# Hand-synchronised Bass kernel for two fused cross-attention layers: five engine programs, a setup phase for keys, values and weights, and a pipelined loop over 16 row blocks

A Trainium2 kernel in raw Bass, reviewed for correctness before it was run.

## The reference

~~~python
import numpy as np
import jax
import jax.numpy as jnp
def _softmax(x, axis=-1):
    return jax.nn.softmax(x, axis=axis)
def _gelu(x):
    return jax.nn.gelu(x, approximate=True)
def _silu(x):
    return jax.nn.silu(x)
def _sigmoid(x):
    return jax.nn.sigmoid(x)
def _layernorm(x, axis=-1, eps=1e-05):
    m = jnp.mean(x, axis=axis, keepdims=True)
    v = jnp.var(x, axis=axis, keepdims=True)
    return (x - m) / jnp.sqrt(v + eps)
def _scatter_add(tgt, idx, src, axis=0):
    return tgt.at[idx].add(src)
def _segment_sum(src, seg, n):
    return jax.ops.segment_sum(src, seg, n)
kernel_name = 'mk_xattn_seq_d2_seqx_r2_0ebb34'
def setup_inputs(seed: int=0):
    np.random.seed(seed)
    _w = jnp.asarray
    def _rec_inputs():
        import jax
        import jax.numpy as jnp
        _rk = jax.random.key(seed)
        x = -0.0002928 + 1 * jax.random.normal(jax.random.fold_in(_rk, 1), (4, 2048, 512), jnp.float32)
        _lenS = 2048 - jax.random.randint(jax.random.fold_in(_rk, 7), (4,), 0, max(1, 2048 // 4) + 1, jnp.int32)
        _lenS2 = 77 - jax.random.randint(jax.random.fold_in(_rk, 8), (4,), 0, max(1, 77 // 4) + 1, jnp.int32)
        _ctx_1024P = jax.random.normal(jax.random.fold_in(_rk, 11), (4, 16, 512), jnp.float32)
        _ctx_1024c = jax.random.dirichlet(jax.random.fold_in(_rk, 511), 0.3 * jnp.ones((16,), jnp.float32), (4, 77))
        _ctx_1024t = jnp.einsum('bsk,bkd->bsd', _ctx_1024c, _ctx_1024P)
        _ctx_1024t = _ctx_1024t * jax.lax.rsqrt(jnp.mean(jnp.square(_ctx_1024t)) + 1e-12) * 0.953939
        ctx_1024 = -1.39393e-06 + 0.999914 * (_ctx_1024t + 0.3 * jax.random.normal(jax.random.fold_in(_rk, 611), (4, 77, 512), jnp.float32))
        return (x, ctx_1024)
    x, ctx_1024 = _rec_inputs()
    def _L0_xattn_setup():
        import jax, jax.numpy as jnp
        import numpy as np
        D = 512
        L = 512
        H = 16
        B, T, N = (2, 1024, 1024)
        def layernorm(x, gamma, beta, eps=1e-05):
            mu = jnp.mean(x, axis=-1, keepdims=True)
            var = jnp.var(x, axis=-1, keepdims=True)
            return (x - mu) * jax.lax.rsqrt(var + eps) * gamma + beta
        key = jax.random.key(seed)
        ks = jax.random.split(key, 5)
        x = jax.random.normal(ks[0], (B, T, D), dtype=jnp.float32)
        xf = jax.random.normal(ks[1], (B, N, L), dtype=jnp.float32)
        Wq = jax.random.normal(ks[2], (D, D), dtype=jnp.float32) / np.sqrt(D)
        Wk = jax.random.normal(ks[3], (L, D), dtype=jnp.float32) / np.sqrt(L)
        Wv = jax.random.normal(ks[4], (L, D), dtype=jnp.float32) / np.sqrt(L)
        gamma_x = jnp.ones((D,), jnp.float32)
        beta_x = jnp.zeros((D,), jnp.float32)
        gamma_f = jnp.ones((L,), jnp.float32)
        beta_f = jnp.zeros((L,), jnp.float32)
        return {'x': x, 'xf': xf, 'Wq': Wq, 'Wk': Wk, 'Wv': Wv, 'gamma_x': gamma_x, 'beta_x': beta_x, 'gamma_f': gamma_f, 'beta_f': beta_f}
    _L0_xattn_all = _L0_xattn_setup()
    _L0_xattn_in = {k: v for k, v in _L0_xattn_all.items() if k in ('Wq', 'Wk', 'Wv', 'gamma_x', 'beta_x', 'gamma_f', 'beta_f')}
    del _L0_xattn_all
    def _L1_xattn_setup():
        import jax, jax.numpy as jnp
        import numpy as np
        D_MODEL = 512
        N_HEADS = 16
        D_K = D_MODEL // N_HEADS
        LN_EPS = 1e-05
        def _attention(query, key_value, W_qkv, b_qkv, W_o, b_o, ln_gamma, ln_beta):
            B, Sq, _ = query.shape
            Skv = key_value.shape[1]
            Wq, Wk, Wv = (W_qkv[:D_MODEL], W_qkv[D_MODEL:2 * D_MODEL], W_qkv[2 * D_MODEL:])
            bq, bk, bv = (b_qkv[:D_MODEL], b_qkv[D_MODEL:2 * D_MODEL], b_qkv[2 * D_MODEL:])
            Q = (query @ Wq.T + bq).reshape(B, Sq, N_HEADS, D_K).transpose(0, 2, 1, 3)
            K = (key_value @ Wk.T + bk).reshape(B, Skv, N_HEADS, D_K).transpose(0, 2, 1, 3)
            V = (key_value @ Wv.T + bv).reshape(B, Skv, N_HEADS, D_K).transpose(0, 2, 1, 3)
            scores = jnp.einsum('bhqd,bhkd->bhqk', Q.astype(jnp.float32), K.astype(jnp.float32))
            scores = scores / np.sqrt(D_K)
            attn = jax.nn.softmax(scores, axis=-1)
            context = jnp.einsum('bhqk,bhkd->bhqd', attn, V.astype(jnp.float32)).astype(query.dtype)
            context = context.transpose(0, 2, 1, 3).reshape(B, Sq, D_MODEL)
            output = context @ W_o.T + b_o
            x = output + query
            mu = jnp.mean(x, axis=-1, keepdims=True)
            var = jnp.mean(jnp.square(x - mu), axis=-1, keepdims=True)
            return (x - mu) / jnp.sqrt(var + LN_EPS) * ln_gamma + ln_beta
        key = jax.random.key(seed)
        ks = jax.random.split(key, 8)
        B, Sq, Skv = (2, 1024, 1024)
        scale = 1.0 / np.sqrt(D_MODEL)
        return {'query': jax.random.normal(ks[0], (B, Sq, D_MODEL), dtype=jnp.float32), 'key_value': jax.random.normal(ks[1], (B, Skv, D_MODEL), dtype=jnp.float32), 'W_qkv': jax.random.normal(ks[2], (3 * D_MODEL, D_MODEL), dtype=jnp.float32) * scale, 'b_qkv': jax.random.normal(ks[3], (3 * D_MODEL,), dtype=jnp.float32) * 0.01, 'W_o': jax.random.normal(ks[4], (D_MODEL, D_MODEL), dtype=jnp.float32) * scale, 'b_o': jax.random.normal(ks[5], (D_MODEL,), dtype=jnp.float32) * 0.01, 'ln_gamma': jnp.ones((D_MODEL,), dtype=jnp.float32), 'ln_beta': jnp.zeros((D_MODEL,), dtype=jnp.float32)}
    _L1_xattn_all = _L1_xattn_setup()
    _L1_xattn_in = {k: v for k, v in _L1_xattn_all.items() if k in ('W_qkv', 'b_qkv', 'W_o', 'b_o', 'ln_gamma', 'ln_beta')}
    del _L1_xattn_all
    return {'x': x, 'ctx_1024': ctx_1024, 'L0_xattn_Wq': _L0_xattn_in['Wq'], 'L0_xattn_Wk': _L0_xattn_in['Wk'], 'L0_xattn_Wv': _L0_xattn_in['Wv'], 'L0_xattn_gamma_x': _L0_xattn_in['gamma_x'], 'L0_xattn_beta_x': _L0_xattn_in['beta_x'], 'L0_xattn_gamma_f': _L0_xattn_in['gamma_f'], 'L0_xattn_beta_f': _L0_xattn_in['beta_f'], 'L1_xattn_W_qkv': _L1_xattn_in['W_qkv'], 'L1_xattn_b_qkv': _L1_xattn_in['b_qkv'], 'L1_xattn_W_o': _L1_xattn_in['W_o'], 'L1_xattn_b_o': _L1_xattn_in['b_o'], 'L1_xattn_ln_gamma': _L1_xattn_in['ln_gamma'], 'L1_xattn_ln_beta': _L1_xattn_in['ln_beta']}
def reference(x, ctx_1024, L0_xattn_Wq, L0_xattn_Wk, L0_xattn_Wv, L0_xattn_gamma_x, L0_xattn_beta_x, L0_xattn_gamma_f, L0_xattn_beta_f, L1_xattn_W_qkv, L1_xattn_b_qkv, L1_xattn_W_o, L1_xattn_b_o, L1_xattn_ln_gamma, L1_xattn_ln_beta):
    import jax
    import jax.numpy as jnp
    def _L0_xattn_ref(x, xf, Wq, Wk, Wv, gamma_x, beta_x, gamma_f, beta_f):
        import jax, jax.numpy as jnp
        import numpy as np
        D = 512
        L = 512
        H = 16
        B, T, N = (2, 1024, 1024)
        def layernorm(x, gamma, beta, eps=1e-05):
            mu = jnp.mean(x, axis=-1, keepdims=True)
            var = jnp.var(x, axis=-1, keepdims=True)
            return (x - mu) * jax.lax.rsqrt(var + eps) * gamma + beta
        Bb, Tt, Dd = x.shape
        Nn = xf.shape[1]
        hd = Dd // H
        scale = 1.0 / np.sqrt(hd).astype(np.float32)
        xn = layernorm(x, gamma_x, beta_x)
        fn = layernorm(xf, gamma_f, beta_f)
        q = (xn @ Wq).reshape(Bb, Tt, H, hd)
        k = (fn @ Wk).reshape(Bb, Nn, H, hd)
        v = (fn @ Wv).reshape(Bb, Nn, H, hd)
        attn = jnp.einsum('bthd,bnhd->btnh', q, k) * scale
        w = jax.nn.softmax(attn, axis=2)
        y = jnp.einsum('btnh,bnhd->bthd', w, v).reshape(Bb, Tt, Dd)
        return x + y
    def _L1_xattn_ref(query, key_value, W_qkv, b_qkv, W_o, b_o, ln_gamma, ln_beta):
        import jax, jax.numpy as jnp
        import numpy as np
        D_MODEL = 512
        N_HEADS = 16
        D_K = D_MODEL // N_HEADS
        LN_EPS = 1e-05
        def _attention(query, key_value, W_qkv, b_qkv, W_o, b_o, ln_gamma, ln_beta):
            B, Sq, _ = query.shape
            Skv = key_value.shape[1]
            Wq, Wk, Wv = (W_qkv[:D_MODEL], W_qkv[D_MODEL:2 * D_MODEL], W_qkv[2 * D_MODEL:])
            bq, bk, bv = (b_qkv[:D_MODEL], b_qkv[D_MODEL:2 * D_MODEL], b_qkv[2 * D_MODEL:])
            Q = (query @ Wq.T + bq).reshape(B, Sq, N_HEADS, D_K).transpose(0, 2, 1, 3)
            K = (key_value @ Wk.T + bk).reshape(B, Skv, N_HEADS, D_K).transpose(0, 2, 1, 3)
            V = (key_value @ Wv.T + bv).reshape(B, Skv, N_HEADS, D_K).transpose(0, 2, 1, 3)
            scores = jnp.einsum('bhqd,bhkd->bhqk', Q.astype(jnp.float32), K.astype(jnp.float32))
            scores = scores / np.sqrt(D_K)
            attn = jax.nn.softmax(scores, axis=-1)
            context = jnp.einsum('bhqk,bhkd->bhqd', attn, V.astype(jnp.float32)).astype(query.dtype)
            context = context.transpose(0, 2, 1, 3).reshape(B, Sq, D_MODEL)
            output = context @ W_o.T + b_o
            x = output + query
            mu = jnp.mean(x, axis=-1, keepdims=True)
            var = jnp.mean(jnp.square(x - mu), axis=-1, keepdims=True)
            return (x - mu) / jnp.sqrt(var + LN_EPS) * ln_gamma + ln_beta
        return _attention(query, key_value, W_qkv, b_qkv, W_o, b_o, ln_gamma, ln_beta)
    x = _L0_xattn_ref(x, ctx_1024, L0_xattn_Wq, L0_xattn_Wk, L0_xattn_Wv, L0_xattn_gamma_x, L0_xattn_beta_x, L0_xattn_gamma_f, L0_xattn_beta_f)
    x = _L1_xattn_ref(x, ctx_1024, L1_xattn_W_qkv, L1_xattn_b_qkv, L1_xattn_W_o, L1_xattn_b_o, L1_xattn_ln_gamma, L1_xattn_ln_beta)
    return x
_drawn_inputs = setup_inputs
def setup_inputs(seed=0):
    import zlib
    import numpy as np
    out = dict(_drawn_inputs(seed))
    spreads = {'L0_xattn_gamma_x': (1.0, 0.2),
     'L0_xattn_beta_x': (0.0, 0.553),
     'L0_xattn_gamma_f': (1.0, 0.2),
     'L0_xattn_beta_f': (0.0, 0.1),
     'L1_xattn_ln_gamma': (1.0, 0.2),
     'L1_xattn_ln_beta': (0.0, 0.1)}
    factors = {'L1_xattn_b_qkv': 7.33, 'L1_xattn_b_o': 7.119}
    for name, (base, spread) in spreads.items():
        noise = np.random.default_rng([zlib.crc32(name.encode()), seed]).standard_normal(out[name].shape)
        drawn = base * np.exp(spread * noise) if base else spread * noise
        out[name] = jnp.asarray(drawn.astype(out[name].dtype))
    for name, factor in factors.items():
        out[name] = (out[name] * factor).astype(out[name].dtype)
    return out
~~~

## The kernel

A first version; none has passed the check yet.

The kernel computes a pre-normalised cross-attention layer and a post-normalised one over 8192 query rows, in 16 blocks of 512. Setup normalises the context, folds gamma into the query weights, builds scaled keys and values for every batch, and splits matmul operands into high and low parts (float32r or fp16) so that three products recover near-fp32 accuracy. Heads are packed four to a block-diagonal key tile, and a ones column in the values yields the softmax denominator. Each engine runs its own `Fori` over the blocks, with semaphore targets computed as linear expressions of the block index.

~~~python
from contextlib import ExitStack
import numpy as np
import concourse.bass as bass
from concourse import mybir
F32 = mybir.dt.float32
F32R = mybir.dt.float32r
F16 = mybir.dt.float16
ALU = mybir.AluOpType
ACT = mybir.ActivationFunctionType
AX = mybir.AxisListType
P = 128
HI, LO = 0, 1
X0, X1 = 0, 1
class Order:
    def __init__(self, first, middle, last, blocks):
        self.first, self.middle, self.last, self.blocks = first, middle, last, blocks
    def done(self, m, item):
        if isinstance(m, int) and m == 0:
            return self.first.index(item) + 1
        if isinstance(m, int) and m == self.blocks - 1:
            return len(self.first) + len(self.middle) * (m - 1) + self.last.index(item) + 1
        return m * len(self.middle) + (len(self.first) - len(self.middle) + self.middle.index(item) + 1)
    def before(self, m, item):
        n = self.done(m, item) - 1
        return None if isinstance(n, int) and n == 0 else n
def build(nc, x, ctx_in, ctxT_in, wq0, wk0, wv0, gx, bx, gf, bf, w1T, bq1, bk1, bv1, woT, bo, lng, lnb, out):
    B, T, D = x.shape
    C = ctx_in.shape[1]
    H = 16
    HD = D // H
    KC = D // P
    TILES = 4
    ROWS = TILES * P
    BLOCKS = B * T // ROWS
    PER_BATCH = T // ROWS
    UNITS = 2 * TILES
    GH = P // HD
    GK = GH * C
    UK = 2 * GK
    CH = -(-UK // P)
    UP = CH * P
    VW = HD + 1
    EPS = 1e-5
    SCALE = 1.0 / float(np.sqrt(np.float32(HD)))
    BC = B * C
    spans = []
    slot = 0
    for j in range(CH):
        a, b = P * j // C, min(-(-min(P * (j + 1), UK) // C), UK // C)
        spans.append((a, b, slot))
        slot += b - a
    SLOTS = slot
    RENEWALS = GH + 1
    def items(*names):
        return [(n[:-1], int(n[-1])) for n in names]
    head = items("zT0", "zT1", "zT2", "zT3", "qa0", "qa1", "qa2", "qa3")
    attn0_plain = {2: ["xT0"], 4: ["xT1"], 6: ["xT2"]}
    attn0_full = {0: ["cT0", "cT1"], 1: ["cT2", "cT3"], 2: ["wo0"], 3: ["wo1", "xT0"], 4: ["wo2"],
                  5: ["xT1"], 6: [], 7: ["xT2"]}
    tail0_plain = items("xT3", "qb0", "qb1", "qb2", "qb3")
    tail0_full = items("wo3", "xT3", "qb0", "qb1", "qb2", "qb3")
    attn0_plain = {u: items(*attn0_plain.get(u, [])) for u in range(UNITS)}
    attn0_full = {u: items(*attn0_full.get(u, [])) for u in range(UNITS)}
    attn1_full = {u: [head[u]] for u in range(UNITS)}
    attn1_last = {u: [] for u in range(UNITS)}
    end = items("cT0", "cT1", "cT2", "cT3", "wo0", "wo1", "wo2", "wo3")
    def flat(d):
        return [i for u in range(UNITS) for i in d[u]]
    first = [("a" + n, t) for n, t in head] + flat(attn0_plain) + tail0_plain + flat(attn1_full)
    middle = flat(attn0_full) + tail0_full + flat(attn1_full)
    last = flat(attn0_full) + tail0_full + flat(attn1_last) + [("e" + n, t) for n, t in end]
    no_wo = lambda l: [i for i in l if not i[0].endswith("wo")]
    MISC = Order(first, middle, last, BLOCKS)
    SPLIT = Order(no_wo(first), no_wo(middle), no_wo(last), BLOCKS)
    def unit(m, layer, u):
        return m * (2 * UNITS) + (layer * UNITS + u + 1)
    ctx = ExitStack()
    with ctx:
        def sb(name, shape, dt=F32):
            return ctx.enter_context(nc.sbuf_tensor(name, shape, dt))
        def sem(name):
            return ctx.enter_context(nc.semaphore(name))
        scores = ctx.enter_context(nc.psum_tensor("scores", [P, 2, 2, 512], F32))
        turned = ctx.enter_context(nc.psum_tensor("turned", [P, 2, 512], F32))
        heads_out = ctx.enter_context(nc.psum_tensor("heads_out", [P, 512], F32))
        misc = ctx.enter_context(nc.psum_tensor("misc", [P, 512], F32))
        ident = sb("ident", [P, P])
        ones = sb("ones", [P, P])
        w_q0 = [sb(f"w_q0_{i}", [P, KC, D], F32R) for i in range(2)]
        w_q1 = [sb(f"w_q1_{i}", [P, KC, D], F32R) for i in range(2)]
        w_o = [sb(f"w_o_{i}", [P, KC, D], F32R) for i in range(2)]
        k_all = [sb(f"k_all{l}", [P, B, 2, H // GH, C], F16) for l in range(2)]
        v_all = [sb(f"v_all{l}", [P, B, 2, 2 * SLOTS, VW], F16) for l in range(2)]
        k_now = [sb(f"k_now{l}", [P, 2, H // GH, GK], F16) for l in range(2)]
        v_now = [sb(f"v_now{l}", [P, 2, 2 * SLOTS, VW], F16) for l in range(2)]
        cols = sb("cols", [P, 10, KC])
        GX, BX, GF, BF, BQ, BK, BQ0, BKS, ZERO = range(9)
        rows_bc = sb("rows_bc", [P, 3, D])
        xin = sb("xin", [P, TILES, D])
        zc = sb("zc", [P, TILES, D])
        x1 = sb("x1", [P, TILES, D])
        x1b = sb("x1b", [P, TILES, D])
        xT = [sb(f"xT{i}", [P, KC, ROWS], F32R) for i in range(2)]
        cT = [sb(f"cT{i}", [P, KC, ROWS], F32R) for i in range(2)]
        q_all = sb("q_all", [P, 4 * KC * ROWS], F16)
        qT = [[q_all[:, (2 * l + i) * KC * ROWS:(2 * l + i + 1) * KC * ROWS].rearrange("p (k r) -> p k r", k=KC)
               for i in range(2)] for l in range(2)]
        prob = [sb(f"prob{i}", [P, UP]) for i in range(2)]
        probT = [[sb(f"probT{i}{s}", [P, UP], F16) for s in range(2)] for i in range(2)]
        top = sb("top", [P, 2, 8])
        rden = sb("rden", [P, 2, 8])
        stat = sb("stat", [P, TILES, 6])
        mv = sb("mv", [P, TILES, 2])
        rstd = sb("rstd", [P, TILES])
        stat2 = sb("stat2", [P, TILES, 6])
        mv2 = sb("mv2", [P, TILES, 2])
        eps = sb("eps", [P, 1])
        idle_pool = sb("idle_pool", [P, 1])
        idle_dve = sb("idle_dve", [P, 1])
        minus_half = sb("minus_half", [P, 1])
        rstd2 = sb("rstd2", [P, TILES])
        s_w = sem("weights_loaded")
        s_x = [sem(f"x_loaded{t}") for t in range(TILES)]
        s_stored = [sem(f"stored{t}") for t in range(TILES)]
        s_misc = sem("misc_made")
        s_high = sem("high_taken")
        s_low = sem("low_taken")
        s_scores = sem("scores_made")
        s_top = sem("top_found")
        s_sub = sem("top_subtracted")
        s_exp = sem("exp_done")
        s_turned = sem("prob_turned")
        s_phigh = sem("prob_high")
        s_plow = sem("prob_low")
        s_pv = sem("heads_made")
        s_rden = sem("denominator_inverted")
        s_norm = sem("heads_normed")
        s_x1 = sem("x1_made")
        s_x1b = sem("x1_biased")
        s_stat = sem("stats_made")
        s_z = sem("z_made")
        s_stat2 = sem("last_stats_made")
        s_rs = sem("rstd_steps")
        s_rs2 = sem("last_rstd_steps")
        s_fin = sem("result_steps")
        s_kv = [sem(f"kv_now_ready{l}") for l in range(2)]
        s_ctx = sem("context_loaded")
        s_ctxT = sem("turned_context_loaded")
        s_cols = sem("columns_loaded")
        s_rows = sem("broadcast_rows_loaded")
        s_wraw = [sem(f"raw_weights_loaded{i}") for i in range(2)]
        s_clear = sem("cleared")
        s_id = sem("ident_ready")
        s_cstat = sem("context_stats")
        s_cz = sem("context_normalised")
        s_cturn = sem("context_turned")
        s_fn = sem("context_scaled")
        s_fsplit = sem("context_split")
        s_wsplit = sem("weights_split")
        s_kvmade = sem("keys_values_made")
        s_kfull = sem("keys_full")
        s_khigh = sem("keys_high")
        s_klow = sem("keys_low")
        s_vfull = sem("values_full")
        s_vhigh = sem("values_high")
        s_vlow = sem("values_low")
        s_bias0 = sem("query_bias_made")
        s_bq0 = sem("query_bias_taken")
        s_place = sem("values_placed")
        s_crs = sem("context_rstd_steps")
        s_bks = sem("small_columns")
        w_raw = [x1, x1b]
        wkv = cT
        fT = [xT[i][:, :, 0:BC] for i in range(2)]
        craw = xin
        fnT = sb("fnT", [P, KC, BC])
        kf = sb("kf", [P, BC])
        vf = sb("vf", [P, D])
        vst = q_all[:, 0:B * 2 * H * VW].rearrange("p (i h v) -> p i h v", i=2 * B, h=H)
        bv_bc = sb("bv_bc", [P, D])
        x_v = x.rearrange("b (n p) d -> (b n) p d", p=P)
        out_v = out.rearrange("b (n p) d -> (b n) p d", p=P)
        def wview(w):
            return w.rearrange("(k p) n -> p k n", p=P)
        w1v = [w1T[:, i * D:(i + 1) * D].rearrange("(k p) n -> p k n", p=P) for i in range(3)]
        jobs = [(wview(wk0), None, wkv), (wview(wv0), None, wkv), (w1v[1], None, wkv), (w1v[2], None, wkv),
                (wview(wq0), GX, w_q0), (w1v[0], None, w_q1), (wview(woT), None, w_o)]
        def vnow(l, i, half, s, n):
            return v_now[l][:, i, half * SLOTS + s:half * SLOTS + s + n, :]
        block = ctx.enter_context(nc.Block())
        places = []
        for half in range(2):
            for j, (a, b, s) in enumerate(spans):
                for h in range(a, b):
                    lo, hi = max(h * C, P * j), min((h + 1) * C, P * (j + 1))
                    places.append((half, h, s + h - a, lo - h * C, hi - h * C, lo - P * j))
        @block.sync
        def _(sp):
            for b in range(B):
                sp.dma_start(craw[0:C, b, :], ctx_in[b]).then_inc(s_ctx, 16)
            for c, src in enumerate((gx, bx, gf, bf, bq1, bk1)):
                sp.dma_start(cols[:, c, :], src).then_inc(s_cols, 16)
            for n in range(2):
                sp.dma_start(w_raw[n][:], jobs[n][0]).then_inc(s_wraw[n], 16)
            sp.dma_start(bv_bc[:], bv1.partition_broadcast(P)).then_inc(s_rows, 16)
            for c, src in enumerate((bo, lng, lnb)):
                sp.dma_start(rows_bc[:, c, :], src.partition_broadcast(P)).then_inc(s_rows, 16)
            for t in range(TILES):
                sp.wait_ge(s_cz, B)
                sp.dma_start(xin[:, t, :], x_v[t]).then_inc(s_x[t], 16)
            sp.wait_ge(s_wsplit, 2)
            sp.dma_start(w_raw[0][:], jobs[2][0]).then_inc(s_wraw[0], 16)
            sp.wait_ge(s_fsplit, 2)
            sp.dma_start(fnT[:], ctxT_in.rearrange("(k p) n -> p k n", p=P)).then_inc(s_ctxT, 16)
            def place(l):
                sp.wait_ge(s_vhigh, B * (l + 1))
                sp.wait_ge(s_vlow, B * (l + 1))
                for half, h, s, a, b, p0 in places:
                    sp.dma_start(v_all[l][p0:p0 + b - a, :, :, half * SLOTS + s, :].rearrange("p b i v -> p (b i) v"),
                                 vst[a:b, :, half * (H // 2) + h, :]).then_inc(s_place, 16)
            def raw(n):
                sp.wait_ge(s_wsplit, 2 * (n - 1))
                sp.dma_start(w_raw[n % 2][:], jobs[n][0]).then_inc(s_wraw[n % 2], 16)
            raw(3)
            sp.wait_ge(s_clear, 10)
            place(0)
            raw(4)
            raw(5)
            sp.wait_ge(s_bias0, 1)
            raw(6)
            place(1)
            def loads_and_stores(m, more, earlier):
                for t in range(TILES):
                    if more:
                        sp.wait_ge(s_x1, m * TILES + (t + 1))
                        sp.dma_start(xin[:, t, :], x_v[bass.ds(m * TILES + (TILES + t), 1)].squeeze(0)
                                     if not isinstance(m, int) else x_v[m * TILES + TILES + t]).then_inc(s_x[t], 16)
                    if earlier:
                        store(m - 1, t)
            def store(m, t):
                sp.wait_ge(s_fin, m * (3 * TILES) + 3 * (t + 1))
                dst = out_v[m * TILES + t] if isinstance(m, int) else out_v[bass.ds(m * TILES + t, 1)].squeeze(0)
                sp.dma_start(dst, x1b[:, t, :]).then_inc(s_stored[t], 16)
            loads_and_stores(0, True, False)
            with sp.Fori(1, BLOCKS - 1) as m:
                loads_and_stores(m, True, True)
            loads_and_stores(BLOCKS - 1, False, True)
            for t in range(TILES):
                store(BLOCKS - 1, t)
            for t in range(TILES):
                sp.wait_ge(s_stored[t], 16 * BLOCKS)
        @block.gpsimd
        def _(pool):
            pool.memset(ones[:], 1.0).then_inc(s_id, 1)
            pool.wait_ge(s_id, 1)
            pool.affine_select(out=ident[:], in_=ones[:], compare_op=ALU.is_equal, fill=0.0, base=0,
                               pattern=[[-1, P]], channel_multiplier=1).then_inc(s_id, 1)
            for l in range(2):
                pool.memset(v_all[l][:], 0.0).then_inc(s_clear, 1)
                pool.memset(k_now[l][:], 0.0).then_inc(s_clear, 1)
            ones_at = vst[0:C, :, :, HD].rearrange("p (b i) h -> p b i h", i=2)
            pool.memset(ones_at[:, :, HI, :], 1.0).then_inc(s_clear, 1)
            pool.memset(ones_at[:, :, LO, :], 0.0).then_inc(s_clear, 1)
            for i in range(2):
                pool.memset(prob[i][:, UK:UP], 0.0).then_inc(s_clear, 1)
            pool.memset(minus_half[:], -0.5).then_inc(s_clear, 1)
            pool.memset(eps[:], EPS).then_inc(s_clear, 1)
            pool.wait_ge(s_clear, 10)
            def carry_wait():
                pool.tensor_tensor(idle_pool[:], minus_half[:], minus_half[:], ALU.add)
            def inverse_deviation(dst, var, n, signal, before):
                pool.tensor_tensor(dst, var, eps[0:n, :], ALU.add).then_inc(signal, 1)
                pool.wait_ge(signal, before + 1)
                pool.tensor_tensor(dst, dst, minus_half[0:n, :], ALU.pow).then_inc(signal, 1)
                pool.wait_ge(signal, before + 2)
                carry_wait()
            for b in range(B):
                pool.wait_ge(s_cstat, 2 * (b + 1))
                inverse_deviation(rstd[0:C, b:b + 1], mv[0:C, b, 1:2], C, s_crs, 2 * b)
                pool.tensor_scalar(zc[0:C, b, :], craw[0:C, b, :], mv[0:C, b, 0:1], rstd[0:C, b:b + 1],
                                   ALU.subtract, ALU.mult).then_inc(s_cz, 1)
            def normalise(m, t):
                if isinstance(m, int) and m == 1:
                    pool.wait_ge(s_misc, MISC.done(0, ("azT", t)))
                elif not isinstance(m, int) or m:
                    pool.wait_ge(s_misc, MISC.done(m - 1, ("cT", t)))
                pool.wait_ge(s_stat, m * (2 * TILES) + 2 * (t + 1))
                inverse_deviation(rstd[:, t:t + 1], mv[:, t, 1:2], P, s_rs, m * (2 * TILES) + 2 * t)
                if isinstance(m, int) and m == 0:
                    pool.wait_ge(s_cturn, KC)
                pool.tensor_scalar(zc[:, t, :], xin[:, t, :], mv[:, t, 0:1], rstd[:, t:t + 1],
                                   ALU.subtract, ALU.mult).then_inc(s_z, 1)
            def add_x(m, t):
                pool.wait_ge(s_norm, unit(m, 0, 2 * t + 1))
                pool.tensor_tensor(x1[:, t, :], x1[:, t, :], xin[:, t, :], ALU.add).then_inc(s_x1, 1)
            def bias_x1(m, t, earlier):
                pool.wait_ge(s_x1, m * TILES + (t + 1))
                if earlier:
                    pool.wait_ge(s_stored[t], 16 * m)
                pool.tensor_tensor(x1b[:, t, :], x1[:, t, :], rows_bc[:, 0, :], ALU.add).then_inc(s_x1b, 1)
            def finish(m, t):
                pool.wait_ge(s_stat2, m * (2 * TILES) + 2 * (t + 1))
                inverse_deviation(rstd2[:, t:t + 1], mv2[:, t, 1:2], P, s_rs2, m * (2 * TILES) + 2 * t)
                n = m * (3 * TILES) + 3 * t
                r = x1b[:, t, :]
                pool.tensor_scalar(r, r, mv2[:, t, 0:1], rstd2[:, t:t + 1], ALU.subtract, ALU.mult).then_inc(s_fin, 1)
                pool.wait_ge(s_fin, n + 1)
                pool.tensor_tensor(r, r, rows_bc[:, 1, :], ALU.mult).then_inc(s_fin, 1)
                pool.wait_ge(s_fin, n + 2)
                pool.tensor_tensor(r, r, rows_bc[:, 2, :], ALU.add).then_inc(s_fin, 1)
            for t in range(TILES):
                normalise(0, t)
            def one(m, more, earlier):
                order = ([("x", 0), ("f", 0), ("f", 1), ("x", 1), ("f", 2), ("x", 2), ("x", 3), ("f", 3)]
                         if earlier else [("x", t) for t in range(TILES)])
                for what, t in order:
                    if what == "x":
                        add_x(m, t)
                    else:
                        finish(m - 1, t)
                for t in range(TILES):
                    if more:
                        normalise(m + 1, t)
                    bias_x1(m, t, earlier)
            one(0, True, False)
            with pool.Fori(1, BLOCKS - 1) as m:
                one(m, True, True)
            one(BLOCKS - 1, False, True)
            for t in range(TILES):
                finish(BLOCKS - 1, t)
        def project(pe, dst, w, act, g):
            n = 0
            for k in range(KC):
                for a, b in ((HI, HI), (HI, LO), (LO, HI)):
                    mm = pe.matmul(dst, w[a][:, k, g * P:(g + 1) * P], act[b][:, k, :],
                                   start=(n == 0), stop=(n == 3 * KC - 1))
                    n += 1
            return mm
        @block.tensor
        def _(pe):
            pe.wait_ge(s_id, 2)
            pe.wait_ge(s_cz, B)
            for k in range(KC):
                if k >= 1:
                    pe.wait_ge(s_fn, k)
                for b in range(B):
                    mm = pe.transpose(misc[:, b * C:(b + 1) * C], zc[0:C, b, k * P:(k + 1) * P],
                                      ident[0:C, 0:C])
                mm.then_inc(s_cturn, 1)
            for l in range(2):
                pe.wait_ge(s_fsplit, 2 * (l + 1))
                pe.wait_ge(s_wsplit, 4 * l + 2)
                for g in range(KC):
                    if g or not l:
                        if g:
                            pe.wait_ge(s_kfull, KC * l + g)
                    else:
                        pe.wait_ge(s_vfull, B * l)
                    project(pe, misc[:, 0:BC], wkv, fT, g).then_inc(s_kvmade, 1)
                pe.wait_ge(s_wsplit, 4 * l + 4)
                for b in range(B):
                    if b:
                        pe.wait_ge(s_vfull, B * l + b)
                    else:
                        pe.wait_ge(s_kfull, KC * (l + 1))
                    n = 0
                    for k in range(KC):
                        for i, j in ((HI, HI), (HI, LO), (LO, HI)):
                            mm = pe.matmul(misc[0:C, :], fT[i][:, k, b * C:(b + 1) * C], wkv[j][:, k, :],
                                           start=(n == 0), stop=(n == 3 * KC - 1))
                            n += 1
                    mm.then_inc(s_kvmade, 1)
            pe.wait_ge(s_cols, 16 * 6)
            pe.wait_ge(s_wraw[0], 16 * 3)
            pe.wait_ge(s_vfull, 2 * B)
            for g in range(KC):
                for k in range(KC):
                    mm = pe.matmul(misc[:, g:g + 1], w_raw[0][:, k, g * P:(g + 1) * P], cols[:, BX, k:k + 1],
                                   start=(k == 0), stop=(k == KC - 1))
            mm.then_inc(s_bias0, 1)
            pe.wait_ge(s_bq0, 1)
            pe.wait_ge(s_wsplit, 2 * len(jobs))
            turns = {"zT": (zc, s_z), "xT": (x1, s_x1), "cT": (zc, s_norm)}
            projections = {"qa": (w_q0, xT), "qb": (w_q1, xT)}
            def do_misc(m, item, count_m, order_item):
                kind, t = item
                free = MISC.before(count_m, order_item)
                if free is not None:
                    pe.wait_ge(s_low, free)
                if kind in turns:
                    src, ready = turns[kind]
                    pe.wait_ge(ready, unit(m, 1, 2 * t + 1) if kind == "cT" else m * TILES + (t + 1))
                    for k in range(KC):
                        mm = pe.transpose(misc[:, k * P:(k + 1) * P], src[:, t, k * P:(k + 1) * P], ident[:])
                elif kind in projections:
                    w, act = projections[kind]
                    mm = project(pe, misc[:], w, act, t)
                else:
                    n = 0
                    for k in range(KC):
                        for i, j in ((HI, HI), (HI, LO), (LO, HI)):
                            mm = pe.matmul(misc[:], cT[i][:, k, t * P:(t + 1) * P], w_o[j][:, k, :],
                                           start=(n == 0), stop=(n == 3 * KC - 1))
                            n += 1
                mm.then_inc(s_misc, 1)
            def make_scores(m, layer, u):
                t, half = u // 2, u % 2
                n = unit(m, layer, u)
                if not (isinstance(m, int) and m == 0 and layer == 0 and u < 2):
                    pe.wait_ge(s_sub, n - 2)
                q = qT[layer]
                for g in range(2):
                    for r, (i, j) in enumerate(((HI, HI), (HI, LO), (LO, HI))):
                        mm = pe.matmul(scores[:, half, g, 0:GK], q[i][:, 2 * half + g, t * P:(t + 1) * P],
                                       k_now[layer][:, j, 2 * half + g, :], start=(r == 0), stop=(r == 2))
                mm.then_inc(s_scores, 1)
            def turn_prob(m, layer, u):
                n = unit(m, layer, u)
                pe.wait_ge(s_exp, n)
                if not (isinstance(m, int) and m == 0 and layer == 0 and u == 0):
                    pe.wait_ge(s_plow, 2 * n - 2)
                for c in range(CH):
                    mm = pe.transpose(turned[:, c // 3, c % 3 * P:(c % 3 + 1) * P], prob[u % 2][:, c * P:(c + 1) * P], ident[:])
                    if c in (2, CH - 1):
                        mm.then_inc(s_turned, 1)
            def weigh_values(m, layer, u):
                n = unit(m, layer, u)
                if not (isinstance(m, int) and m == 0 and layer == 0 and u == 0):
                    pe.wait_ge(s_norm, n - 1)
                half, y = u % 2, heads_out
                pt = probT
                for c, (a, b, s) in enumerate(spans):
                    if c in (0, 3):
                        pe.wait_ge(s_plow, 2 * n - (1 if c == 0 else 0))
                    for i, j in ((HI, HI), (HI, LO), (LO, HI)):
                        mm = pe.matmul(y[:, a * VW:b * VW], pt[i][u % 2][:, c * P:(c + 1) * P],
                                       vnow(layer, j, half, s, b - a),
                                       start=(c == 0 and i == HI and j == HI),
                                       stop=(c == CH - 1 and i == LO), skip_group_check=True)
                mm.then_inc(s_pv, 1)
            def attend(m, layer, plan, count_m):
                pe.wait_ge(s_kv[layer], m * RENEWALS + RENEWALS)
                make_scores(m, layer, 0)
                make_scores(m, layer, 1)
                for u in range(UNITS):
                    turn_prob(m, layer, u)
                    if u + 2 < UNITS:
                        make_scores(m, layer, u + 2)
                    for item in plan[u]:
                        src_m = m - 1 if item[0] in ("cT", "wo") else m + 1 if item[0] in ("zT", "qa") else m
                        do_misc(src_m, item, m, item)
                    weigh_values(m, layer, u)
            for item in head:
                do_misc(0, item, 0, ("a" + item[0], item[1]))
            def one(m, plan0, tail, plan1):
                pe.wait_ge(s_low, MISC.done(0, ("aqa", KC - 1)) if isinstance(m, int) and m == 0
                           else MISC.done(m - 1, ("qa", KC - 1)))
                attend(m, 0, plan0, m)
                for item in tail:
                    do_misc(m - 1 if item[0] == "wo" else m, item, m, item)
                pe.wait_ge(s_low, MISC.done(m, ("qb", KC - 1)))
                attend(m, 1, plan1, m)
            one(0, attn0_plain, tail0_plain, attn1_full)
            with pe.Fori(1, BLOCKS - 1) as m:
                one(m, attn0_full, tail0_full, attn1_full)
            one(BLOCKS - 1, attn0_full, tail0_full, attn1_last)
            for item in end:
                do_misc(BLOCKS - 1, item, BLOCKS - 1, ("e" + item[0], item[1]))
        targets = {"zT": xT, "xT": xT, "cT": cT}
        def high_low(kind, t, i):
            if kind in targets:
                return targets[kind][i][:, :, t * P:(t + 1) * P], misc[:].rearrange("p (k r) -> p k r", k=KC)
            return qT[0 if kind == "qa" else 1][i][:, t, :], misc[:]
        bias_col = {"qa": BQ0, "qb": BQ}
        @block.scalar
        def _(act):
            for l in range(2):
                for g in range(KC):
                    act.wait_ge(s_kfull, KC * l + g + 1)
                    act.activation(k_all[l][:, :, HI, g, :], kf[:].rearrange("p (b c) -> p b c", b=B),
                                   ACT.Copy).then_inc(s_khigh, 1)
                for b in range(B):
                    act.wait_ge(s_vfull, B * l + b + 1)
                    if l and not b:
                        act.wait_ge(s_place, 16 * len(places))
                    act.activation(vst[0:C, 2 * b + HI, :, 0:HD], vf[0:C, :].rearrange("p (h d) -> p h d", h=H),
                                   ACT.Copy).then_inc(s_vhigh, 1)
            act.wait_ge(s_bq0, 1)
            act.wait_ge(s_place, 2 * 16 * len(places))
            def take_high(count_m, kind, t, order_item):
                act.wait_ge(s_misc, MISC.done(count_m, order_item))
                dst, src = high_low(kind, t, HI)
                if kind in bias_col:
                    act.activation(dst, src, ACT.Identity, bias=cols[:, bias_col[kind], t:t + 1]).then_inc(s_high, 1)
                else:
                    act.activation(dst, src, ACT.Copy).then_inc(s_high, 1)
            def exponent(m, layer, u):
                act.wait_ge(s_sub, unit(m, layer, u))
                p = prob[u % 2][:, 0:UK]
                act.activation(p, p, ACT.Exp).then_inc(s_exp, 1)
            def prob_high(m, layer, u):
                for part, (a, b) in enumerate(((0, 3 * P), (3 * P, UP))):
                    act.wait_ge(s_turned, 2 * unit(m, layer, u) - 1 + part)
                    act.activation(probT[HI][u % 2][:, a:b], turned[:, part, 0:b - a], ACT.Copy).then_inc(s_phigh, 1)
            def attend(m, layer, plan):
                exponent(m, layer, 0)
                for u in range(UNITS):
                    prob_high(m, layer, u)
                    if u + 1 < UNITS:
                        exponent(m, layer, u + 1)
                    for item in plan[u]:
                        if item[0] != "wo":
                            take_high(m, *item, item)
            for kind, t in head:
                take_high(0, kind, t, ("a" + kind, t))
            def one(m, plan0, tail, plan1):
                attend(m, 0, plan0)
                for item in tail:
                    if item[0] != "wo":
                        take_high(m, *item, item)
                attend(m, 1, plan1)
            one(0, attn0_plain, tail0_plain, attn1_full)
            with act.Fori(1, BLOCKS - 1) as m:
                one(m, attn0_full, tail0_full, attn1_full)
            one(BLOCKS - 1, attn0_full, tail0_full, attn1_last)
            for kind, t in end:
                if kind != "wo":
                    take_high(BLOCKS - 1, kind, t, ("e" + kind, t))
        @block.vector
        def _(dve):
            dve.wait_ge(s_ctx, 16 * B)
            for b in range(B):
                dve.bn_stats(stat[0:C, b, :], craw[0:C, b, :]).then_inc(s_cstat, 1)
                dve.wait_ge(s_cstat, 2 * b + 1)
                dve.bn_aggr(mv[0:C, b, :], stat[0:C, b, :]).then_inc(s_cstat, 1)
            dve.wait_ge(s_cols, 16 * 6)
            for k in range(KC):
                dve.wait_ge(s_cturn, k + 1)
                dve.tensor_scalar(fnT[:, k, :], misc[:, 0:BC], cols[:, GF, k:k + 1], cols[:, BF, k:k + 1],
                                  ALU.mult, ALU.add).then_inc(s_fn, 1)
            def split_context(l):
                dve.tensor_copy(fT[HI], fnT[:]).then_inc(s_fsplit, 1)
                dve.wait_ge(s_fsplit, 2 * l + 1)
                dve.tensor_tensor(fT[LO], fnT[:], fT[HI].bitcast(F32), ALU.subtract).then_inc(s_fsplit, 1)
            def split_weights(n):
                _, scale, (high, low) = jobs[n]
                raw = w_raw[n % 2]
                dve.wait_ge(s_wraw[n % 2], 16 * (n // 2 + 1))
                if scale is None:
                    dve.tensor_copy(high[:], raw[:]).then_inc(s_wsplit, 1)
                    dve.wait_ge(s_wsplit, 2 * n + 1)
                    dve.tensor_tensor(low[:], raw[:], high[:].bitcast(F32), ALU.subtract).then_inc(s_wsplit, 1)
                    return
                for k in range(KC):
                    ins = dve.tensor_scalar(high[:, k, :], raw[:, k, :], cols[:, scale, k:k + 1], None, ALU.mult)
                ins.then_inc(s_wsplit, 1)
                dve.wait_ge(s_wsplit, 2 * n + 1)
                for k in range(KC):
                    ins = dve.scalar_tensor_tensor(low[:, k, :], raw[:, k, :], cols[:, scale, k:k + 1],
                                                   high[:, k, :].bitcast(F32), ALU.mult, ALU.subtract)
                ins.then_inc(s_wsplit, 1)
            dve.wait_ge(s_fn, KC)
            split_context(0)
            dve.tensor_scalar(cols[:, BKS, :], cols[:, BK, :], SCALE, None, ALU.mult).then_inc(s_bks, 1)
            dve.memset(cols[:, ZERO, :], 0.0).then_inc(s_bks, 1)
            dve.wait_ge(s_bks, 2)
            split_weights(0)
            for l in range(2):
                for g in range(KC):
                    n = KC * l + g + 1
                    dve.wait_ge(s_kvmade, 2 * KC * l + g + 1)
                    if n > 1:
                        dve.wait_ge(s_klow, n - 1)
                    dve.tensor_scalar(kf[:], misc[:, 0:BC], SCALE, cols[:, BKS if l else ZERO, g:g + 1],
                                      ALU.mult, ALU.add).then_inc(s_kfull, 1)
                    dve.wait_ge(s_kfull, n)
                    dve.wait_ge(s_khigh, n)
                    dve.tensor_tensor(k_all[l][:, :, LO, g, :], kf[:].rearrange("p (b c) -> p b c", b=B),
                                      k_all[l][:, :, HI, g, :], ALU.subtract).then_inc(s_klow, 1)
                split_weights(2 * l + 1)
                for b in range(B):
                    n = B * l + b + 1
                    dve.wait_ge(s_kvmade, 2 * KC * l + KC + b + 1)
                    if n > 1:
                        dve.wait_ge(s_vlow, n - 1)
                    if l:
                        if not b:
                            dve.wait_ge(s_rows, 16 * 4)
                        dve.tensor_tensor(vf[0:C, :], misc[0:C, :], bv_bc[0:C, :], ALU.add).then_inc(s_vfull, 1)
                    else:
                        dve.tensor_copy(vf[0:C, :], misc[0:C, :]).then_inc(s_vfull, 1)
                    dve.wait_ge(s_vfull, n)
                    dve.wait_ge(s_vhigh, n)
                    dve.tensor_tensor(vst[0:C, 2 * b + LO, :, 0:HD], vf[0:C, :].rearrange("p (h d) -> p h d", h=H),
                                      vst[0:C, 2 * b + HI, :, 0:HD], ALU.subtract).then_inc(s_vlow, 1)
                if not l:
                    dve.wait_ge(s_ctxT, 16)
                    split_context(1)
                    split_weights(2)
            split_weights(4)
            dve.wait_ge(s_bias0, 1)
            dve.tensor_copy(cols[:, BQ0, :], misc[:, 0:KC]).then_inc(s_bq0, 1)
            split_weights(5)
            split_weights(6)
            dve.wait_ge(s_bq0, 1)
            dve.wait_ge(s_cz, B)
            def take_low(count_m, kind, t, order_item, src_m):
                if kind == "wo":
                    dve.wait_ge(s_misc, MISC.done(count_m, order_item))
                    dve.wait_ge(s_x1b, src_m * TILES + (t + 1))
                    dve.tensor_tensor(x1b[:, t, :], misc[:], x1b[:, t, :], ALU.add).then_inc(s_low, 1)
                    dve.wait_ge(s_low, MISC.done(count_m, order_item))
                    n = src_m * (2 * TILES) + 2 * t
                    dve.bn_stats(stat2[:, t, :], x1b[:, t, :]).then_inc(s_stat2, 1)
                    dve.wait_ge(s_stat2, n + 1)
                    dve.memset(idle_dve[:], 0.0)
                    dve.bn_aggr(mv2[:, t, :], stat2[:, t, :]).then_inc(s_stat2, 1)
                    return
                dve.wait_ge(s_high, SPLIT.done(count_m, order_item))
                dst, src = high_low(kind, t, LO)
                high, _ = high_low(kind, t, HI)
                if kind in bias_col:
                    dve.scalar_tensor_tensor(dst, src, cols[:, bias_col[kind], t:t + 1], high, ALU.add,
                                             ALU.subtract).then_inc(s_low, 1)
                else:
                    dve.tensor_tensor(dst, src, high.bitcast(F32), ALU.subtract).then_inc(s_low, 1)
            def x_stats(m, t):
                n = m * (2 * TILES) + 2 * t
                dve.wait_ge(s_x[t], 16 * m + 16)
                if not (isinstance(m, int) and m == 0):
                    dve.wait_ge(s_z, (m - 1) * TILES + (t + 1))
                dve.bn_stats(stat[:, t, :], xin[:, t, :]).then_inc(s_stat, 1)
                dve.wait_ge(s_stat, n + 1)
                dve.memset(idle_dve[:], 0.0)
                dve.bn_aggr(mv[:, t, :], stat[:, t, :]).then_inc(s_stat, 1)
            def subtract_top(m, layer, u):
                n = unit(m, layer, u)
                s = scores[:, u % 2, :, 0:GK].rearrange("p g (h c) -> p g h c", c=C)
                mx = top[:, u % 2, :].rearrange("p (g h) -> p g h", g=2)
                dve.wait_ge(s_scores, n)
                dve.tensor_reduce(mx, s, AX.X, ALU.max).then_inc(s_top, 1)
                dve.wait_ge(s_top, n)
                if not (isinstance(m, int) and m == 0 and layer == 0 and u < 2):
                    dve.wait_ge(s_turned, 2 * n - 4)
                dve.tensor_tensor(prob[u % 2][:, 0:UK].rearrange("p (g h c) -> p g h c", g=2, c=C), s,
                                  mx.unsqueeze(3).to_broadcast([P, 2, GH, C]),
                                  ALU.subtract).then_inc(s_sub, 1)
            def prob_low(m, layer, u):
                for part, (a, b) in enumerate(((0, 3 * P), (3 * P, UP))):
                    dve.wait_ge(s_phigh, 2 * unit(m, layer, u) - 1 + part)
                    dve.tensor_tensor(probT[LO][u % 2][:, a:b], turned[:, part, 0:b - a], probT[HI][u % 2][:, a:b],
                                      ALU.subtract).then_inc(s_plow, 1)
            def norm_heads(m, layer, u):
                n = unit(m, layer, u)
                t, half = u // 2, u % 2
                y = heads_out[:, 0:8 * VW].rearrange("p (h v) -> p h v", v=VW)
                dve.wait_ge(s_pv, n)
                dve.reciprocal(rden[:, u % 2, :], y[:, :, HD]).then_inc(s_rden, 1)
                dve.wait_ge(s_rden, n)
                to = (x1, zc)[layer][:, t, half * (D // 2):(half + 1) * (D // 2)]
                if layer == 0 and not (isinstance(m, int) and m == 0):
                    dve.wait_ge(s_x1b, (m - 1) * TILES + (t + 1))
                if layer == 1:
                    at_end = isinstance(m, int) and m == BLOCKS - 1
                    dve.wait_ge(s_misc, MISC.done(m, ("cT" if at_end else "zT", t)))
                dve.tensor_tensor(to.rearrange("p (h d) -> p h d", d=HD), y[:, :, 0:HD],
                                  rden[:, u % 2, :].unsqueeze(2).to_broadcast([P, 8, HD]),
                                  ALU.mult).then_inc(s_norm, 1)
            def renew_kv(m, layer):
                n = m // PER_BATCH
                if not (isinstance(m, int) and m == 0):
                    dve.wait_ge(s_pv, unit(m - 1, layer, UNITS - 1))
                else:
                    dve.wait_ge(s_clear, 10)
                    dve.wait_ge(s_klow, 2 * KC)
                    dve.wait_ge(s_place, 2 * 16 * len(places))
                ks = k_all[layer][:, n] if isinstance(n, int) else k_all[layer][:, bass.ds(n, 1)].squeeze(1)
                vs = v_all[layer][:, n] if isinstance(n, int) else v_all[layer][:, bass.ds(n, 1)].squeeze(1)
                for h in range(GH):
                    r = slice(h * HD, (h + 1) * HD)
                    dve.tensor_copy(k_now[layer][r, :, :, h * C:(h + 1) * C], ks[r]).then_inc(s_kv[layer], 1)
                dve.tensor_copy(v_now[layer][:], vs).then_inc(s_kv[layer], 1)
            def attend(m, layer, plan):
                subtract_top(m, layer, 0)
                for u in range(UNITS):
                    if u >= 1:
                        norm_heads(m, layer, u - 1)
                    prob_low(m, layer, u)
                    if u + 1 < UNITS:
                        subtract_top(m, layer, u + 1)
                    for kind, t in plan[u]:
                        take_low(m, kind, t, (kind, t), m - 1 if kind == "wo" else m)
                norm_heads(m, layer, UNITS - 1)
            renew_kv(0, 0)
            for t in range(TILES):
                x_stats(0, t)
            for kind, t in head:
                take_low(0, kind, t, ("a" + kind, t), 0)
            def one(m, plan0, tail, plan1, more):
                renew_kv(m, 1)
                attend(m, 0, plan0)
                for kind, t in tail:
                    take_low(m, kind, t, (kind, t), m - 1 if kind == "wo" else m)
                if more:
                    renew_kv(m + 1, 0)
                    for t in range(TILES):
                        x_stats(m + 1, t)
                attend(m, 1, plan1)
            one(0, attn0_plain, tail0_plain, attn1_full, True)
            with dve.Fori(1, BLOCKS - 1) as m:
                one(m, attn0_full, tail0_full, attn1_full, True)
            one(BLOCKS - 1, attn0_full, tail0_full, attn1_last, False)
            for kind, t in end:
                take_low(BLOCKS - 1, kind, t, ("e" + kind, t), BLOCKS - 1)
_OUT = ((4, 2048, 512), "float32")
def kernel(x, ctx_1024, L0_xattn_Wq, L0_xattn_Wk, L0_xattn_Wv, L0_xattn_gamma_x, L0_xattn_beta_x,
           L0_xattn_gamma_f, L0_xattn_beta_f, L1_xattn_W_qkv, L1_xattn_b_qkv, L1_xattn_W_o, L1_xattn_b_o,
           L1_xattn_ln_gamma, L1_xattn_ln_beta):
    import concourse.bacc as bacc
    from concourse.bass_utils import run_bass_kernel_spmd
    def column(v):
        return np.ascontiguousarray(np.asarray(v).reshape(4, 128).T)
    c = np.asarray(ctx_1024)
    b = np.asarray(L1_xattn_b_qkv)
    arrays = {
        "x": np.asarray(x), "ctx_rows": c,
        "ctx_turned": np.ascontiguousarray(c.reshape(-1, c.shape[-1]).T),
        "wq0": np.asarray(L0_xattn_Wq), "wk0": np.asarray(L0_xattn_Wk), "wv0": np.asarray(L0_xattn_Wv),
        "gx": column(L0_xattn_gamma_x), "bx": column(L0_xattn_beta_x),
        "gf": column(L0_xattn_gamma_f), "bf": column(L0_xattn_beta_f),
        "w1_turned": np.ascontiguousarray(np.asarray(L1_xattn_W_qkv).T),
        "bq1": column(b[0:512]), "bk1": column(b[512:1024]), "bv1": np.ascontiguousarray(b[1024:1536]),
        "wo_turned": np.ascontiguousarray(np.asarray(L1_xattn_W_o).T),
        "bo": np.asarray(L1_xattn_b_o), "ln_gamma": np.asarray(L1_xattn_ln_gamma),
        "ln_beta": np.asarray(L1_xattn_ln_beta),
    }
    nc = bacc.Bacc("TRN2", target_bir_lowering=False, num_devices=1)
    args = [nc.dram_tensor(n, a.shape, mybir.dt.from_np(a.dtype), kind="ExternalInput").ap()
            for n, a in arrays.items()]
    out = nc.dram_tensor("result", _OUT[0], F32, kind="ExternalOutput").ap()
    build(nc, *args, out)
    return run_bass_kernel_spmd(nc, [arrays], core_ids=[0]).results[0]["result"]
~~~

## The check

The check is the build for the chip, then a run in the instruction-level simulator with its race detector on. The run must end, and the outputs must be finite and agree with the reference within bounds. The ways it can end:

A. it passes
B. a data race: two accesses to the same memory (SBUF, PSUM or DRAM) that nothing orders, a PSUM bank conflict among them
C. a semaphore race: a wait that different increments can meet, or an increment or clear that is not ordered with a wait and can change what the wait sees
D. deadlock or hang: instructions wait on each other for ever, whether the build finds the cycle, the simulator stops, or the run times out
E. NaN or inf turns up in an output or on the way
F. wrong values: finite, but they differ from the reference by more than the check allows
G. a read of memory that was never written or still holds another tile's data, or an access out of bounds
H. the build refuses the kernel: no space, an operand or instruction that the hardware rules do not allow, or a check of the builder such as low-precision accumulation
I. the chip stops the program with an error

## The review, before the run

**Sizes.** C=77, GK=308, UK=616, CH=5, BLOCKS=16. `spans` gives 2+3+2+3+2 = 12 slots.
- SBUF adds up to about 210.7 kB per partition. The Trainium skill's SBUF page leaves about 208 KiB (212,992 B) after the descriptor scratch. It fits by roughly 2 kB.
- PSUM is 4 banks for `scores`, 2 for `turned`, 1 for `heads_out` and 1 for `misc`: exactly 8.

**`misc` bank.** PE writes, ACT reads, DVE reads.
- `first`, `middle` and `last` each hold 24 items, so `done(m)` is 24m+index+1 everywhere. At m-1=0 the loop formula gives 24 for `qa3`, which agrees with `first`.
- SPLIT is 24, then 20 per block. Its constant `len(first)-len(middle)` = 4 is right.
- PE waits `s_low` for the preceding item, and DVE waits `s_high` except for `wo`, which ACT skips. No two engines meet in the bank.

**Attention pipeline.**
- `make_scores` waits `s_sub` n-2.
- `prob` is reused after `s_turned` 2n-4, which covers both parts of unit n-2.
- `turned` is reused after `s_plow` 2n-2. ACT and DVE work on it in turn through `s_phigh`.
- `probT` is rewritten after `s_turned` of unit n, which PE issues after weighing unit n-1.
- `heads_out` is guarded by `s_norm` n-1.

**`heads_out` accumulation.** One `start` is issued per unit, on chunk 0. Later chunks add where bits are set and overwrite fresh columns, the first idiom on the skill's PSUM page. All 264 columns are written before the read.

**`zc` shared by two uses.** Normalise(m+1) waits for `cT` in block m, or `azT` when m+1 is 1. Layer-1 `norm_heads` waits for `zT`, or for `cT` in the last block. All these names exist in the lists.

**`x1`, `x1b`, `xin`.**
- `norm_heads` of layer 0 waits `s_x1b` of the previous block. DVE has already taken the matching `xT`.
- `bias_x1` waits `s_stored[t]` 16*m.
- Reloading `xin` waits `s_x1`.

**Setup aliases.**
- `w_raw` is `x1`/`x1b`, `wkv` is `cT`, `fT` is `xT`, and `vst` lies in `q_all`.
- `raw(n)` waits `2*(n-1)` splits, which frees the right buffer. Job 6 also waits `s_bias0`, after PE has read job 4.
- ACT waits `16*len(places)` = 384 before layer 1 rewrites `vst`, and 768 before queries land there. Second-round placement DMAs cannot start before the 384 wait passes, so that count is unambiguous.
- `split_context(1)` follows `s_kvmade` 8.

**Key and value renewal.** Five increments per block match `m * RENEWALS + RENEWALS`. The rewrite waits for the last `s_pv` of that layer's previous block.

**Deadlock.** Pool's order x0 f0 f1 x1 f2 x2 x3 f3 matches PE's wo0 (u2), wo1 and xT0 (u3), wo2 (u4), xT1 (u5), xT2 (u7), then wo3 and xT3 in the tail. SP's load t=3 needs only store t=2 before it. No cycle was found.

**Uninitialised reads.** `k_now`, `v_all` and the `prob` tail are cleared under `s_clear` 10, and ten increments exist. The ones columns are set before placement.

**Same-engine reads.** `rstd`, `stat`, `top`, `rden`, the high halves and `BKS` each have a wait on their producer.

**Numerics.** Three products per matmul, the row maximum subtracted, and the denominator taken from the same split probabilities. Biases, gamma, beta and SCALE follow the reference.

**Least trusted.** The builder surface deserves the least trust: `ALU.pow` in a GpSimd `tensor_tensor`, register-valued waits, `m // PER_BATCH` feeding `bass.ds(n, 1)`, a float32r stationary operand 77 columns wide, and the 2 kB of SBUF slack. The `carry_wait` and `idle_dve` instructions suggest that some limits on waits were already met and worked around. Nothing in the shown code contradicts a stated rule.

Chances: A 62, B 9, C 3, D 4, E 2, F 5, G 3, H 10, I 2.

Forecast: A

## The result

The version passed the check.

## Why

The run shows only that the whole version builds, ends without a reported race and agrees with the reference. No variant with a part left out was run, so every "would break" below is reasoning, not run.

**`misc`, one bank for 24 products per block.** PE waits `pe.wait_ge(s_low, free)` before each product after the first, and DVE raises `s_low` after its read. ACT reads before DVE through `dve.wait_ge(s_high, SPLIT.done(count_m, order_item))`. `first`, `middle` and `last` each hold 24 items, so targets stay linear in `m`. SPLIT has 24, then 20 per middle block and 16 in the last, because ACT skips `wo`. At m=1 its formula gives 20+4+index+1, which continues from 24. Using MISC counts for `s_high` would ask for increments that never come.

**`zc`, normalised x and layer-1 heads in turn.** Pool waits for `cT` before it overwrites a tile, or for `azT` for block 1; for block 0 it waits for `s_cturn`. `norm_heads` then waits for `zT`, or for `cT` in the last block, where no new z is written. Asking for `zT` in the last block would fail already in Python, since `last` has no such item.

**`heads_out`.** Only chunk 0's high-high product carries `start`. The spans overlap: heads 0–1, 1–3, 3–4, 4–6, 6–7. A `start` on every chunk would clear the bank's bits, and head 1's sum from chunk 0 would be overwritten, giving finite wrong values.

**`turned` and `prob`.** Each unit raises `s_turned` twice and `s_plow` twice. PE waits `2 * n - 2` on `s_plow`, which covers both parts of the previous unit. DVE waits `2 * n - 4` on `s_turned`, which covers the last reader of the same `prob` buffer.

**`vst` inside `q_all`.** It spans 4224 of 8192 elements, so it reaches into both layer-0 query tiles and the first layer-1 tile. There are 24 placements per layer. ACT waits 384 before refilling and 768 before any query lands. The second round cannot add to the first count early, because it needs `s_vhigh` 8, which ACT raises only after the 384 wait.

**`rows_bc`.** Pool reads it with no wait on `s_rows`. The order is transitive: DVE runs `dve.wait_ge(s_rows, 16 * 4)` in setup, and Pool's first `add_x` waits on `s_norm`, which DVE raises later. Dropping DVE's wait would leave both Pool's reads and DVE's `bv_bc` read without any wait on `s_rows`.

**`mv2`.** DVE rewrites it in the `wo` step only after `s_x1b`. Pool raises that in `bias_x1`, after `finish` for the previous block and after `s_stored[t]`, so the old statistics are no longer in use.

**Space.** The declared tensors add up to 210,720 bytes per partition, and PSUM uses all eight banks. The build accepted this.

The pass does not settle which waits are redundant, what `carry_wait` and the `idle_dve` writes contribute, or how far the output lies inside the bounds.

## On a chip

The Trainium skill's page "VectorE: DVE Perf Modes" warns that on trn2 semaphore increments at a high rate from one engine can deadlock another, and that dense on-completion increments from several engines should be spaced; this kernel raises a semaphore after nearly every step on PE, ACT, DVE and Pool; nothing shown tells whether the simulator models that. Nothing shown here ran on a chip, so timing, and the accuracy there of `ACT.Exp`, `ALU.pow` and float32r rounding, remain open.

## The review in hindsight

The forecast was right. The deciding step was the count of `first`, `middle` and `last` at 24 items each, with SPLIT at 24 and then 20 (the review does not say that the last block has 16; its formula for that block uses the index in `last`, so the targets hold). It shows that the linear targets join at the first and last block, on which the reuse of `misc`, `zc` and the transposed tiles largely rests. Working out 384 and 768 for `s_place`, and why the first is unambiguous, closed the `vst` alias.

There are gaps. The review never mentions that Pool reads `rows_bc` without waiting on `s_rows`. That looks like a race until the chain through DVE's setup wait and `s_norm` is followed. It likewise leaves out `mv2`, which DVE rewrites for each block after Pool has read the old values; `s_x1b` orders that rewrite after the reads.

The remark that `carry_wait` and `idle_dve` "suggest that some limits on waits were already met and worked around" is a guess: the name `carry_wait` hints at it, but no run or tool message shown supports it.

## What to carry to other kernels

In a kernel with hand-written semaphores and a loop peeled at both ends, count the increments per block for each peeled form and check that the linear formula meets them at both joins. When several DMAs share one semaphore, accept a count below the final total if it is the full increment of every DMA started so far and later DMAs cannot start before that wait has passed. When an engine reads a loaded buffer without a wait of its own, look for a chain through another engine's wait before calling it a race, and name the line that carries it. When matmuls of one accumulation have overlapping columns in a PSUM bank, check that in each round only the first one issued there carries the start flag.
